# A change to a kernel

A Trainium2 kernel in Tile for eight cores. Each change is traced through the code before it is run; then its result is given, and at the end why.

## The inputs

From the reference program:

~~~python
kernel_name = 'mk_conv_preact_d1_conv_nchw128_15c5c1'
_drawn_inputs = setup_float32
def setup_float32(seed: int = 0):
    np.random.seed(seed)
    _w = jnp.asarray
    def _rec_inputs():
        import jax
        import jax.numpy as jnp
        _gk = jax.random.key(0)
        x = -9.26e-05 + 0.9999 * jax.random.normal(jax.random.fold_in(_gk, 1), (128, 128, 48, 48), jnp.float32)
        return x
    x = _rec_inputs()
    def _L0_conv_setup():
        import jax, jax.numpy as jnp
        import numpy as np
        B, H, W = (128, 48, 48)
        CEN_IN, CEN_OUT, DIR_IN, DIR_OUT, CEN_K, DIR_K = (32, 32, 24, 24, 3, 5)
        C_IN = CEN_IN + 4 * DIR_IN
        def _dwconv(x, k):
            C = x.shape[1]
            return jax.lax.conv_general_dilated(x, k[:, None], window_strides=(1, 1), padding='SAME', dimension_numbers=('NCHW', 'OIHW', 'NCHW'), feature_group_count=C)
        key = jax.random.key(0)
        ks = jax.random.split(key, 8)
        s = 0.1
        return {'x': jax.random.normal(ks[0], (B, C_IN, H, W), dtype=jnp.float32), 'cen_tensor': jax.random.normal(ks[1], (CEN_IN, CEN_K, CEN_K), dtype=jnp.float32) * s, 'dir_tensor': jax.random.normal(ks[2], (DIR_IN, DIR_K), dtype=jnp.float32) * s, 'cen2cen': jax.random.normal(ks[3], (CEN_OUT, CEN_IN), dtype=jnp.float32) * s, 'par2cen': jax.random.normal(ks[4], (CEN_OUT, DIR_IN), dtype=jnp.float32) * s, 'dia2cen': jax.random.normal(ks[5], (CEN_OUT, DIR_IN), dtype=jnp.float32) * s, 'cen2dir': jax.random.normal(ks[6], (DIR_OUT, CEN_IN), dtype=jnp.float32) * s, 'dir2dir': jax.random.normal(ks[7], (DIR_OUT, DIR_IN), dtype=jnp.float32) * s}
    _L0_conv_all = _L0_conv_setup()
    _L0_conv_in = {k: v for k, v in _L0_conv_all.items() if k in ('cen_tensor', 'dir_tensor', 'cen2cen', 'par2cen', 'dia2cen', 'cen2dir', 'dir2dir', )}
    del _L0_conv_all
    return {
        "x": x,
        "L0_conv_cen_tensor": _L0_conv_in["cen_tensor"],
        "L0_conv_dir_tensor": _L0_conv_in["dir_tensor"],
        "L0_conv_cen2cen": _L0_conv_in["cen2cen"],
        "L0_conv_par2cen": _L0_conv_in["par2cen"],
        "L0_conv_dia2cen": _L0_conv_in["dia2cen"],
        "L0_conv_cen2dir": _L0_conv_in["cen2dir"],
        "L0_conv_dir2dir": _L0_conv_in["dir2dir"],
    }
def setup_float32(seed=0):
    import zlib
    import numpy as np
    out = dict(_drawn_inputs(seed))
    spreads = {}
    factors = {}
    for name, (base, spread) in spreads.items():
        noise = np.random.default_rng([zlib.crc32(name.encode()), seed]).standard_normal(out[name].shape)
        drawn = base * np.exp(spread * noise) if base else spread * noise
        out[name] = jnp.asarray(drawn.astype(out[name].dtype))
    for name, factor in factors.items():
        out[name] = (out[name] * factor).astype(out[name].dtype)
    return out
def setup_inputs():
    return {k: jnp.asarray(v).astype(jnp.bfloat16) for k, v in setup_float32(0).items()}
~~~

## The kernel

This version passes the check below.

~~~python
import numpy as np
from concourse import mybir
import concourse.bass as bass
from concourse.expressions import smin, smax
from concourse.libnrt import PhysicalAddress, logical_to_physical_core_id, get_dma_mask_from_physical
bf = mybir.dt.bfloat16
f32 = mybir.dt.float32
ET = mybir.EngineType
AF = mybir.ActivationFunctionType
OP = mybir.AluOpType
HW = 2304
NSLOT = 22
OWN = 3
NBUF = 4
STAG = 3
RING = 3
R1_SLOTS = (0, 1, 2, 3, 4, 6, 8, 10, 12, 14, 16)
ALL_FAR = (0, 4, 5, 6)
def active_sets():
    sets, k = [], 0
    for s in range(NSLOT):
        cores = [0] if s < OWN else []
        cores += [1] if s in R1_SLOTS else []
        cores += [2, 3]
        skip = None
        if s not in ALL_FAR:
            skip = 4 + k % 4
            k += 1
        sets.append(cores + [c for c in (4, 5, 6, 7) if c != skip])
    return sets
ACTIVE = active_sets()
FIRST_IMG = [1 + sum(len(a) for a in ACTIVE[:s]) for s in range(NSLOT + 1)]
assert FIRST_IMG[-1] == 129
def input_shard_spec():
    return {}
def taps():
    c = [(dy, dx) for dy in (-1, 0, 1) for dx in (-1, 0, 1)]
    c.sort(key=lambda t: t != (0, 0))
    lst = [(0, (t[0] + 1) * 3 + t[1] + 1, t[0], t[1]) for t in c]
    dirs = {2: lambda k: (0, k - 2), 3: lambda k: (k - 2, 0), 4: lambda k: (k - 2, k - 2), 1: lambda k: (k - 2, 2 - k)}
    for seg in (2, 3, 4, 1):
        for k in (0, 1, 3, 4, 2):
            lst.append((seg, k) + dirs[seg](k))
    return lst
TAPS = taps()
NT = len(TAPS)
PER = 2 * NT
SEG_C0 = (0, 96, 32, 56, 80)
def image_of(s, core):
    return (FIRST_IMG[s] + ACTIVE[s].index(core)) % 128
def entries(s):
    return [c for c in ACTIVE[s] if c > 0]
def local(ch):
    return ch if ch < 32 else ch - 96 if ch >= 104 else (ch - 32) % 24
def seg_of(ch):
    return 0 if ch < 32 else (2, 3, 4, 1)[(ch - 32) // 24]
def kernel(tc, ins, outs):
    nc = tc.nc
    x = ins["x"]
    out = outs[0]
    ov = out.rearrange("b c h w -> b c (h w)")
    W = {k.replace("L0_conv_", ""): v for k, v in ins.items()}
    pid = nc.sync.partition_id()
    e = np.zeros((32, 8, 128), np.float32)
    for k in range(32):
        e[k, 0, k] = 1
    for j in range(4):
        for k in range(24):
            e[k, 1, 32 + 24 * j + k] = 1
            e[k, 2 + j, 32 + 24 * j + k] = 1
    for q in range(4):
        for k in range(32):
            e[k, 6, 32 * q + k] = 1
            if k < 24:
                e[k, 7, 32 * q + 8 + k] = 1
    consts = nc.inline_tensor(e.astype(mybir.dt.np(bf)))
    fc = np.zeros((128, 128 + 10 + 5), np.float32)
    for ch in range(128):
        for m in range(128):
            if local(ch) // 4 == (m % 32) // 4:
                fc[ch, m] = 0.25
        fc[ch, 128 + 2 * seg_of(ch): 130 + 2 * seg_of(ch)] = 1.0
    for p in range(128):
        l = p % 32
        for s in range(5):
            pad = (s == 1 and l < 8) or (s >= 2 and l >= 24)
            fc[p, 138 + s] = 1.0 if pad else 1e-5
    fcd = nc.inline_tensor(fc)
    with tc.sbuf_pool(name="one", bufs=1) as one, tc.sbuf_pool(name="op", bufs=5) as opool, \
            tc.sbuf_pool(name="sm", bufs=3) as sm, tc.sbuf_pool(name="rv", bufs=1) as rvp, \
            tc.psum_pool(name="cv", bufs=7) as cvp, tc.psum_pool(name="sp", bufs=1) as spp:
        cst = one.tile([32, 8, 128], bf, name="cst")
        fct = one.tile([128, 143], f32, name="fct")
        z = one.tile([32, 7, 4, 32], bf, name="z")
        zt = one.tile([32, 14], bf, name="zt")
        tapv = one.tile([128, 19], f32, name="tapv")
        at = [one.tile([128, 128], bf, name=f"at{s}") for s in range(5)]
        wt = [one.tile([128, 128], bf, name=f"wt{t}") for t in range(NT)]
        raws = [one.tile([128, 5, 16, 48], bf, name=f"raw{k}") for k in range(NBUF)]
        ress = [one.tile([128, HW], bf, name=f"res{k}") for k in range(NBUF)]
        dummy = one.tile([128, 1], f32, name="dummy")
        def load_from(i, b, img):
            raw, res = raws[i % NBUF], ress[i % NBUF]
            if i == 0:
                for h in range(2):
                    src = bass.AP(b.tensor, b.offset + 1152 * h, [[HW, 128], [1, 1152]])
                    nc.sync.dma_start(out=res[:, 1152 * h:1152 * h + 1152], in_=src)
            else:
                nc.sync.dma_start(out=res[:], in_=b.rearrange("b c h w -> (b c) (h w)"))
            if img not in (0, 127):
                for s in (0, 2, 3, 4, 1):
                    src = bass.AP(b.tensor, b.offset + (SEG_C0[s] * HW - 96), [[576, 4], [HW, 32], [1, 768]])
                    dst = raw[:, s].rearrange("p a b -> p (a b)")
                    nc.sync.dma_start(out=dst, in_=src)
                return
            for s0, ns, c0, cs in ((0, 2, 0, 96), (2, 3, 32, 24)):
                for q in range(4):
                    r0, r1 = max(12 * q - 2, 0), min(12 * q + 14, 48)
                    l0 = r0 - (12 * q - 2)
                    n = (r1 - r0) * 48
                    src = bass.AP(b.tensor, b.offset + (c0 * HW + r0 * 48), [[HW, 32], [cs * HW, ns], [1, n]])
                    dst = raw[32 * q:32 * q + 32, s0:s0 + ns, l0:l0 + r1 - r0, :].rearrange("p s a b -> p s (a b)")
                    nc.sync.dma_start(out=dst, in_=src)
        def load(i):
            idx = pid + FIRST_IMG[i]
            for c in range(8):
                if c not in ACTIVE[i]:
                    idx = idx - smin(smax(pid - c, 0), 1)
            load_from(i, x[bass.ds(idx, 1)], None)
        bns = {}
        def bn(i, k):
            if k == 0:
                bns[i] = sm.tile([128, 6, 6], f32, name="bn")
            nc.vector.bn_stats(out=bns[i][:, k], in_=ress[i % NBUF][:, 384 * k:384 * k + 384])
        def aggr(i):
            mv = sm.tile([128, 2], f32, name="mv")
            st = sm.tile([128, 5, 2], f32, name="st")
            nc.vector.bn_aggr(out=mv[:], in_=bns.pop(i)[:].rearrange("p a b -> p (a b)"))
            nc.vector.scalar_tensor_tensor(out=mv[:, 1:2], in0=mv[:, 0:1], scalar=mv[:, 0:1], in1=mv[:, 1:2], op0=OP.mult, op1=OP.add)
            nc.vector.tensor_tensor(out=st[:], in0=fct[:, 128:138].rearrange("p (a b) -> p a b", b=2),
                                    in1=mv[:].unsqueeze(1).broadcast_to([128, 5, 2]), op=OP.mult)
            return st
        def stats_mm(st):
            sp = spp.tile([128, 5, 2], f32, name="sp")
            nc.tensor.matmul(sp[:].rearrange("p a b -> p (a b)"), fct[:, 0:128], st[:].rearrange("p a b -> p (a b)"), start=True, stop=True)
            return sp
        def post1(sp):
            m2 = sm.tile([128, 5], f32, name="m2")
            sd = sm.tile([128, 5], f32, name="sd")
            mean = sm.tile([128, 5], f32, name="mean")
            nc.vector.tensor_copy(out=mean[:], in_=sp[:, :, 0])
            nc.vector.scalar_tensor_tensor(out=m2[:], in0=mean[:], scalar=-1.0, in1=mean[:], op0=OP.mult, op1=OP.mult)
            nc.vector.tensor_tensor(out=m2[:], in0=sp[:, :, 1], in1=m2[:], op=OP.add)
            nc.vector.scalar_tensor_tensor(out=m2[:], in0=m2[:], scalar=0.0, in1=fct[:, 138:143], op0=OP.max, op1=OP.add)
            nc.scalar.sqrt(out=sd[:], in_=m2[:])
            return mean, sd
        def post2(i, mean, sd, order):
            raw = raws[i % NBUF]
            rs = sm.tile([128, 5], f32, name="rs")
            nbias = sm.tile([128, 5], f32, name="nbias")
            nc.vector.reciprocal(out=rs[:], in_=sd[:])
            nc.vector.scalar_tensor_tensor(out=nbias[:], in0=mean[:], scalar=-1.0, in1=rs[:], op0=OP.mult, op1=OP.mult)
            for s, eng in order:
                v = raw[:, s].rearrange("p a b -> p (a b)")
                if eng == "v":
                    nc.vector.tensor_scalar(out=v, in0=v, scalar1=rs[:, s:s + 1], scalar2=nbias[:, s:s + 1], op0=OP.mult, op1=OP.add)
                else:
                    nc.scalar.activation(out=v, in_=v, func=AF.Identity, scale=rs[:, s:s + 1], bias=nbias[:, s:s + 1])
        def setup_dma():
            nc.vector.memset(z[:], 0.0)
            nc.vector.memset(zt[:], 0.0)
            nc.vector.memset(dummy[:], 1.0)
            nc.scalar.dma_start(out=zt[:, 0:9], in_=W["cen_tensor"].rearrange("c a b -> c (a b)"))
            nc.scalar.dma_start(out=zt[0:24, 9:14], in_=W["dir_tensor"][:])
            nc.gpsimd.dma_start(out=cst[:], in_=consts[:])
            for k, nm in enumerate(("cen2cen", "cen2dir", "par2cen", "dir2dir", "dia2cen")):
                o, n = W[nm].shape
                wb = W[nm][:]
                eng = nc.scalar if k < 2 else nc.gpsimd
                eng.dma_start(out=z[0:o, k, :, 0:n], in_=bass.AP(wb.tensor, wb.offset, [[n, o], [0, 4], [1, n]]))
            nc.gpsimd.dma_start(out=fct[:], in_=fcd[:])
            nc.scalar.sqrt(out=dummy[:], in_=dummy[:])
            nc.gpsimd.tensor_copy(out=z[:, 5, :, 8:32], in_=z[:, 3, :, 0:24])
            nc.gpsimd.tensor_copy(out=z[:, 6, :, 8:32], in_=z[:, 4, :, 0:24])
        def setup_w1():
            rep = lambda m: z[:, m].rearrange("p a b -> p (a b)")
            tp = spp.tile([128, 19], f32, name="sp")
            nc.tensor.matmul(tp[:, 0:14], cst[:, 6], zt[:], start=True, stop=True)
            nc.tensor.matmul(tp[:, 14:19], cst[:, 7], zt[:, 9:14], start=True, stop=True)
            nc.scalar.copy(out=tapv[:], in_=tp[:])
            comp = {0: ((0, 0), (1, 1)), 2: ((2, 0), (3, 2)), 3: ((2, 0), (3, 3)), 4: ((4, 0), (3, 4)), 1: ((6, 0), (5, 5))}
            for s in (0, 2, 3, 4, 1):
                ps = cvp.tile([128, 512], f32, name="cv")
                for n, (m, ei) in enumerate(comp[s]):
                    nc.tensor.matmul(ps[:, 0:128], rep(m), cst[:, ei], start=(n == 0), stop=(n == 1))
                nc.scalar.copy(out=at[s][:], in_=ps[:, 0:128])
                if s == 0:
                    tap_weights("a", range(0, 5))
        def tap_weights(eng, ts):
            for t in ts:
                s, k, dy, dx = TAPS[t]
                col = k if s == 0 else (14 + k if s == 1 else 9 + k)
                sc = tapv[:, col:col + 1]
                if eng == "a":
                    nc.scalar.activation(out=wt[t][:], in_=at[s][:], func=AF.Copy, scale=sc)
                else:
                    e = nc.vector if eng == "v" else nc.gpsimd
                    e.tensor_scalar(out=wt[t][:], in0=at[s][:], scalar1=sc, scalar2=None, op0=OP.mult)
        ps_of, o_of = {}, {}
        def step(q, g):
            i, r = divmod(g, PER)
            ch, t = divmod(r, NT)
            raw, res = raws[i % NBUF], ress[i % NBUF]
            if t == 0:
                ps_of[q] = cvp.tile([128, 512], f32, name="cv")
            ps = ps_of[q]
            s, k, dy, dx = TAPS[t]
            ra, rb = 12 * q + 6 * ch, 12 * q + 6 * ch + 6
            a = max(ra, -dy, 0) - ra
            b = min(rb, 48 - dy) - ra
            ca, cb = max(0, -dx), min(48, 48 - dx)
            pv = ps[:, 0:288].rearrange("p (a b) -> p a b", b=48)[:, a:b, ca:cb]
            l = 6 * ch + 2
            rv = raw[32 * q:32 * q + 32, s, l + a + dy:l + b + dy, ca + dx:cb + dx]
            nc.tensor.matmul(pv, wt[t][32 * q:32 * q + 32, :], rv, start=(t == 0), stop=(t == NT - 1))
            if t == NT - 1:
                sl = slice(ra * 48, rb * 48)
                if i == 0:
                    if (i, ch) not in o_of:
                        o_of[(i, ch)] = opool.tile([128, 4, 288], bf, name=f"oh{ch}", bufs=1)
                    ot = o_of[(i, ch)][:, q]
                else:
                    if i not in o_of:
                        o_of[i] = opool.tile([128, HW], bf, name="o")
                    ot = o_of[i][:, sl]
                nc.vector.tensor_tensor(out=ot, in0=ps[:, 0:288], in1=res[:, sl], op=OP.add)
        recv = rvp.tile([128, RING, 7, HW], bf, name="recv")
        def route(arm, core):
            d = logical_to_physical_core_id(arm.logical - arm.logical % 8 + core, 0)
            return dict(pid=PhysicalAddress.from_phys(d, 0).pnc, routing_id=arm.pa.rid,
                        dma_engine_mask=get_dma_mask_from_physical(arm.pa.phys, d))
        def runs(cores):
            out_runs = []
            for c in cores:
                if out_runs and out_runs[-1][-1] == c - 1:
                    out_runs[-1].append(c)
                else:
                    out_runs.append([c])
            return out_runs
        INC = lambda c: 16 if c < 4 else 8
        def exchange(cc, data, half1, credit, s, half=None, fetch=None):
            ents = entries(s)
            b = s % RING
            if half is not None:
                groups = [[c] for c in ents]
            elif s < OWN + 1:
                groups = [[c] for c in ents]
            else:
                groups = runs([c for c in ents if c < 4]) + runs([c for c in ents if c >= 4])
            w = slice(None) if half is None else slice(half * 1152, half * 1152 + 1152)
            for arm in tc.SwitchCoreId([ET.Pool, ET.SP], n=128):
                r = arm.logical % 8
                if fetch is not None and r in ACTIVE[fetch]:
                    img = image_of(fetch, r)
                    load_from(fetch, x[img:img + 1], img)
                if r == 0:
                    hv = lambda img: ov[img].rearrange("c (q k n) -> c k q n", q=4, k=2)[:, half]
                    if half is not None:
                        for q in range(4):
                            nc.sync.dma_start(out=hv(image_of(s, 0))[:, q], in_=o_of[(0, half)][:, q])
                    elif s < OWN:
                        nc.sync.dma_start(out=ov[image_of(s, 0)], in_=o_of[s][:])
                    cc.wait_entry_barrier(synchronizes=[])
                    for g in groups:
                        n = len(g)
                        for c in g:
                            sem = (half1 if half else data[b])[c - 1]
                            cc.wait_inc(sem, INC(c), acquire=[recv[:, b, c - 1, w]])
                        img = image_of(s, g[0])
                        if [image_of(s, c) for c in g] != list(range(img, img + n)):
                            for c in g:
                                nc.sync.dma_start(out=ov[image_of(s, c)], in_=recv[:, b, c - 1])
                        elif half is not None:
                            nc.sync.dma_start(out=hv(img), in_=recv[:, b, g[0] - 1, w].rearrange("p (q n) -> p q n", q=4))
                        else:
                            nc.sync.dma_start(out=ov[img:img + n].rearrange("b c f -> c b f"), in_=recv[:, b, g[0] - 1:g[0] - 1 + n])
                    if half != 0:
                        for c in ents:
                            if any(c in ACTIVE[s2] for s2 in range(s + RING, NSLOT, RING)):
                                cc.remote_sem_update(credit[b], **route(arm, c), release=[recv[:, b, c - 1]])
                elif r in ents:
                    if any(r in ACTIVE[s2] for s2 in range(s - RING, -1, -RING)):
                        cc.wait_inc(credit[b], INC(r), block_collective=True)
                    sem = (half1 if half else data[b])[r - 1]
                    src = o_of[s][:] if half is None else o_of[(0, half)][:].rearrange("p a b -> p (a b)")
                    cc.remote_dma(recv[:, b, r - 1, w], src, remote_sem=sem, **route(arm, 0))
                else:
                    cc.wait_entry_barrier(synchronizes=[])
        STEADY = ((0, "v"), (2, "a"), (3, "a"), (4, "a"), (1, "a"))
        FIRST = ((0, "v"), (2, "a"), (3, "v"), (4, "a"), (1, "v"))
        N = NSLOT
        with tc.manual_schedule(engines={ET.PE, ET.DVE, ET.Activation, ET.Pool}), \
                tc.collective(replica_groups=[list(range(8))], shared_outs=[recv[:]], sems=8 * RING + 7,
                              alternate_barrier_sems=True) as cc:
            sems = list(cc.sems)
            data = [sems[7 * b:7 * b + 7] for b in range(RING)]
            half1 = sems[7 * RING:7 * RING + 7]
            credit = sems[7 * RING + 7:]
            send = lambda s, half=None, fetch=None: exchange(cc, data, half1, credit, s, half, fetch if fetch is not None and fetch < N else None)
            setup_dma()
            load(0)
            load(1)
            load(2)
            setup_w1()
            for k in range(6):
                bn(0, k)
            st = aggr(0)
            tap_weights("p", range(19, NT))
            tap_weights("a", range(5, 9))
            tap_weights("v", range(9, 13))
            nc.gpsimd.memset(ress[3][:], 0.0)
            nc.gpsimd.memset(raws[3][:], 0.0)
            ms = post1(stats_mm(st))
            post2(0, *ms, FIRST)
            tap_weights("v", range(13, 19))
            BN_AT = (9, 12, 15, 18, 21, 24)
            for t in range(PER * N + 3 * STAG):
                i, r = divmod(t, PER)
                if i < N:
                    if i + 1 < N:
                        if r in BN_AT:
                            bn(i + 1, BN_AT.index(r))
                        if r == 27:
                            st = aggr(i + 1)
                        if r == 38:
                            ms = post1(stats_mm(st))
                        if r == 44:
                            post2(i + 1, *ms, STEADY)
                for q in range(4):
                    g = t - STAG * q
                    if 0 <= g < PER * N:
                        step(q, g)
                if t == NT + 3 * STAG:
                    send(0, 0, 3)
                if r == 10 and i >= 1:
                    send(i - 1, 1 if i == 1 else None, i + 3)
            send(N - 1)
~~~

## The check

Each version is built for the chip and then run in the instruction-level simulator with its race detector on. The run must end, and the outputs must be finite and agree with the reference within bounds. A version can fail by a data race, a semaphore race, a deadlock, NaN or inf, wrong values, a read of memory that it has not written, or a refusal by the build. The simulator fills memory that was never written with NaN and refuses most reads of bytes that still belong to an earlier tile. Tile gives a tile its slot at its first write; tiles of one tag take their slots in the order in which the code first writes them, while other ready work may be reordered; a deadlock over slots is found when the kernel is built.

## Change 1, to the kernel above

~~~diff
--- before.py
+++ after.py
@@ -99,19 +99,19 @@
         raws = [one.tile([128, 5, 16, 48], bf, name=f"raw{k}") for k in range(NBUF)]
         ress = [one.tile([128, HW], bf, name=f"res{k}") for k in range(NBUF)]
         dummy = one.tile([128, 1], f32, name="dummy")
-        def load_from(i, b, img):
+        def load_from(eng, i, b, img):
             raw, res = raws[i % NBUF], ress[i % NBUF]
             if i == 0:
                 for h in range(2):
                     src = bass.AP(b.tensor, b.offset + 1152 * h, [[HW, 128], [1, 1152]])
-                    nc.sync.dma_start(out=res[:, 1152 * h:1152 * h + 1152], in_=src)
+                    eng.dma_start(out=res[:, 1152 * h:1152 * h + 1152], in_=src)
             else:
-                nc.sync.dma_start(out=res[:], in_=b.rearrange("b c h w -> (b c) (h w)"))
+                eng.dma_start(out=res[:], in_=b.rearrange("b c h w -> (b c) (h w)"))
             if img not in (0, 127):
                 for s in (0, 2, 3, 4, 1):
                     src = bass.AP(b.tensor, b.offset + (SEG_C0[s] * HW - 96), [[576, 4], [HW, 32], [1, 768]])
                     dst = raw[:, s].rearrange("p a b -> p (a b)")
-                    nc.sync.dma_start(out=dst, in_=src)
+                    eng.dma_start(out=dst, in_=src)
                 return
             for s0, ns, c0, cs in ((0, 2, 0, 96), (2, 3, 32, 24)):
                 for q in range(4):
@@ -120,13 +120,13 @@
                     n = (r1 - r0) * 48
                     src = bass.AP(b.tensor, b.offset + (c0 * HW + r0 * 48), [[HW, 32], [cs * HW, ns], [1, n]])
                     dst = raw[32 * q:32 * q + 32, s0:s0 + ns, l0:l0 + r1 - r0, :].rearrange("p s a b -> p s (a b)")
-                    nc.sync.dma_start(out=dst, in_=src)
+                    eng.dma_start(out=dst, in_=src)
         def load(i):
             idx = pid + FIRST_IMG[i]
             for c in range(8):
                 if c not in ACTIVE[i]:
                     idx = idx - smin(smax(pid - c, 0), 1)
-            load_from(i, x[bass.ds(idx, 1)], None)
+            load_from(nc.sync, i, x[bass.ds(idx, 1)], None)
         bns = {}
         def bn(i, k):
             if k == 0:
@@ -234,6 +234,7 @@
                         o_of[i] = opool.tile([128, HW], bf, name="o")
                     ot = o_of[i][:, sl]
                 nc.vector.tensor_tensor(out=ot, in0=ps[:, 0:288], in1=res[:, sl], op=OP.add)
+        spare = one.tile([128, 1], bf, name="spare")
         recv = rvp.tile([128, RING, 7, HW], bf, name="recv")
         def route(arm, core):
             d = logical_to_physical_core_id(arm.logical - arm.logical % 8 + core, 0)
@@ -248,6 +249,7 @@
                     out_runs.append([c])
             return out_runs
         INC = lambda c: 16 if c < 4 else 8
+        CREDIT = 2
         def exchange(cc, data, half1, credit, s, half=None, fetch=None):
             ents = entries(s)
             b = s % RING
@@ -262,7 +264,7 @@
                 r = arm.logical % 8
                 if fetch is not None and r in ACTIVE[fetch]:
                     img = image_of(fetch, r)
-                    load_from(fetch, x[img:img + 1], img)
+                    load_from(nc.gpsimd, fetch, x[img:img + 1], img)
                 if r == 0:
                     hv = lambda img: ov[img].rearrange("c (q k n) -> c k q n", q=4, k=2)[:, half]
                     if half is not None:
@@ -284,23 +286,25 @@
                             nc.sync.dma_start(out=hv(img), in_=recv[:, b, g[0] - 1, w].rearrange("p (q n) -> p q n", q=4))
                         else:
                             nc.sync.dma_start(out=ov[img:img + n].rearrange("b c f -> c b f"), in_=recv[:, b, g[0] - 1:g[0] - 1 + n])
-                    if half != 0:
-                        for c in ents:
-                            if any(c in ACTIVE[s2] for s2 in range(s + RING, NSLOT, RING)):
-                                cc.remote_sem_update(credit[b], **route(arm, c), release=[recv[:, b, c - 1]])
+                    if s >= RING:
+                        cc.wait_inc(credit[b], CREDIT, acquire=[spare[:]])
+                    if half != 0 and s + RING < NSLOT:
+                        cc.remote_sem_update_broadcast(credit[b], release=[recv[:, b]])
                 elif r in ents:
-                    if any(r in ACTIVE[s2] for s2 in range(s - RING, -1, -RING)):
-                        cc.wait_inc(credit[b], INC(r), block_collective=True)
+                    if s >= RING:
+                        cc.wait_inc(credit[b], CREDIT, block_collective=True)
                     sem = (half1 if half else data[b])[r - 1]
                     src = o_of[s][:] if half is None else o_of[(0, half)][:].rearrange("p a b -> p (a b)")
                     cc.remote_dma(recv[:, b, r - 1, w], src, remote_sem=sem, **route(arm, 0))
                 else:
                     cc.wait_entry_barrier(synchronizes=[])
+                    if s >= RING:
+                        cc.wait_inc(credit[b], CREDIT, acquire=[spare[:]])
         STEADY = ((0, "v"), (2, "a"), (3, "a"), (4, "a"), (1, "a"))
         FIRST = ((0, "v"), (2, "a"), (3, "v"), (4, "a"), (1, "v"))
         N = NSLOT
         with tc.manual_schedule(engines={ET.PE, ET.DVE, ET.Activation, ET.Pool}), \
-                tc.collective(replica_groups=[list(range(8))], shared_outs=[recv[:]], sems=8 * RING + 7,
+                tc.collective(replica_groups=[list(range(8))], shared_outs=[recv[:], spare[:]], sems=8 * RING + 7,
                               alternate_barrier_sems=True) as cc:
             sems = list(cc.sems)
             data = [sems[7 * b:7 * b + 7] for b in range(RING)]
~~~

### Trace

1. The hunks in order.
- `load_from` gains `eng`; every `nc.sync.dma_start` in it becomes `eng.dma_start` (`raws`, `ress`).
- `load(i)` passes `nc.sync`.
- `spare`, [128, 1] bf16, joins pool `one`.
- `CREDIT = 2`.
- The fetch in each arm passes `nc.gpsimd`.
- Core 0: per-core `remote_sem_update` becomes one `remote_sem_update_broadcast(credit[b], release=[recv[:, b]])`, preceded by a wait for `s >= RING`.
- Senders wait `CREDIT` for every `s >= RING`.
- Idle cores gain the same wait, after `wait_entry_barrier`.
- `shared_outs` gains `spare[:]`.

2. Do the moved loads stay legal and ordered? Each moves bf16 HBM to bf16 SBUF without cast or transpose, which the Pool queue allows. The image bounds are unchanged: image 0 and image 127 take the clipped path, the others read from 96 elements below their segment. At i = 1, r = 10, `send(0, 1, 4)` loads slot 4 into `raws[0]`. The last step of image 0 for q = 3 is at t = 57 + 9 = 66, and the send is at t = 68, after it in trace order. Tile sees those reads of `raws[0]` and `ress[0]` and emits the waits. The first fetch, `send(0, 0, 3)` at t = 38, writes `raws[3]` and `ress[3]`, which Pool memsets earlier; a DMA after a memset of the same tile is again a tracked dependency.

3. Can a Pool queue that blocks on such a load close a cycle? The fetch stands before the collective instructions of the same exchange. It waits on matmuls and VectorE adds of an image already traced. Those wait on earlier loads, and on `o` slots: five of them, freed once exchange i has sent. At image i the exchange of i - 1 is issued, so at most a few are live. On core 0 the data wait for s needs senders to have passed credit s - 3, which core 0 issues in an earlier exchange. No cycle is visible here.

4. Is the new memory fine? `spare` costs one small allocation. The large users are `recv` 3·7·4608 = 96768 bytes, `raws` 30720, `ress` 18432, `o` 23040, `oh0`/`oh1` 4608, `wt` 7424; together 180992, and the remainder is a few KiB. That is far below about 208 KiB. `spare` is read by no compute instruction; it appears only in `acquire` and `shared_outs`, so no unwritten byte reaches an output.

5. Do credit counts balance? Broadcasts run for `half != 0 and s + RING < NSLOT`, so s = 0 (half 1 only), 1, ..., 18: nineteen. Waits run on every core for s = 3..21: nineteen. For b = 0 the broadcasts are s = 0, 3, ..., 18 and the waits are s = 3, 6, ..., 21, seven each; b = 1 and b = 2 have six each. The totals agree provided a broadcast adds 2 on each of the eight cores, core 0 included. The builder's code for the broadcast is not printed; 16 split among 8 fits the constant.

6. Is `recv` still protected? Core 0's broadcast releases `recv[:, b]`, so it follows the SP stores out of that slot. A sender at s + 3 waits for that credit before `remote_dma`. At s = 3 core 4, for instance, waits 2 from broadcast 0 and then writes `recv[:, 0, 3]`. That data path is ordered.

7. Can two broadcasts meet one wait? The removed code sent credit to c only when c was in `ents`, after core 0 had received c's data for that slot. A core's next credit on the same semaphore thus always followed that core's previous wait: wait, data, core 0's data wait, next credit. The new code raises `credit[b]` on all cores, active or not.

8. Take b = 0, s = 3. The skips are k = 0, 1, 2 for s = 1, 2, 3, giving cores 4, 5, 6. So `entries(3)` is [1, 2, 3, 4, 5, 7], and core 6 takes the `else` arm: `cc.wait_entry_barrier(synchronizes=[])`, then `cc.wait_inc(credit[b], CREDIT, acquire=[spare[:]])`. That wait is meant for broadcast 0.
Core 0 in exchange 3 passes the entry barrier, waits data from 1, 2, 3, 4, 5 and 7, waits its own credit of 2, then issues broadcast 3 on the same `credit[0]`. None of those waits depends on core 6 having done its credit wait.

9. Does core 0's own credit wait close this? It shows that broadcast 0 landed on core 0's semaphore. The Trainium skill's page on DMA states that an increment is the sum of writes from engines that finish independently, and that nothing orders DMAs across the engines. Core 0's copy arriving says nothing about core 6's copy.

10. Does the entry barrier close it? Core 6's readiness must be given no later than the barrier that it itself waits for, and the credit wait stands after that barrier in the arm. Core 0 needs only that readiness. Broadcast 3 is issued inside exchange 3, before core 0 enters exchange 4.

11. The consequence on core 6: `credit[0]` may stand at 4, or at 2 made of one increment from broadcast 0 and one from broadcast 3, when the wait at s = 3 runs. The wait for 2 can be met by different increments. The DMA page warns of this case, where two DMAs in flight share one semaphore. Core 6 does nothing with `recv` at s = 3, so values need not suffer, but the wait itself is ambiguous.

12. Does it recur? At s = 5 core 1 is idle (5 is not in `R1_SLOTS`) and waits `credit[2]` while core 0 can issue broadcast 5 on it. The same holds for the skipped core of most later slots up to s = 18. At s = 6 all seven are senders, so that trip is ordered.

13. Forecast. Space, buffers, totals and `recv` reuse close. The fault met first is expected at s = 3 on core 6: broadcast 3 on `credit[0]` is not ordered after the wait for broadcast 0. It holds on every schedule as a missing order, while wrong values or a hang would need particular timing. The uncertainty is what the unprinted broadcast and barrier add in order. A semaphore race is forecast.

Verdict before the run: it fails with a semaphore race (chance of passing: 30 in 100).

### Result

The version passed the check.

## Why change 1 passed

A near version failed with a semaphore race:

~~~text
concourse.bass_interp.WorkerRaceCondition: Worker process crashed during simulation: 7 (exit code 1)
Worker 7 raised bass_rust.SemaphoreRace: Pool (I-37417) waits for semaphore $129 collective_28_88 >= 2, which can be met by core 0 (I-1645) (incremented it to 2) and also by core 0 (I-5535) (incremented it to 4): on hardware the wait may pass after either.
~~~

From that version to this one:

~~~diff
--- before.py
+++ after.py
@@ -235,4 +235,5 @@
                     ot = o_of[i][:, sl]
                 nc.vector.tensor_tensor(out=ot, in0=ps[:, 0:288], in1=res[:, sl], op=OP.add)
+        spare = one.tile([128, 1], bf, name="spare")
         recv = rvp.tile([128, RING, 7, HW], bf, name="recv")
         def route(arm, core):
@@ -286,4 +287,6 @@
                         else:
                             nc.sync.dma_start(out=ov[img:img + n].rearrange("b c f -> c b f"), in_=recv[:, b, g[0] - 1:g[0] - 1 + n])
+                    if s >= RING:
+                        cc.wait_inc(credit[b], CREDIT, acquire=[spare[:]])
                     if half != 0 and s + RING < NSLOT:
                         cc.remote_sem_update_broadcast(credit[b], release=[recv[:, b]])
@@ -294,13 +297,13 @@
                     src = o_of[s][:] if half is None else o_of[(0, half)][:].rearrange("p a b -> p (a b)")
                     cc.remote_dma(recv[:, b, r - 1, w], src, remote_sem=sem, **route(arm, 0))
-                elif s >= RING:
-                    cc.wait_inc(credit[b], CREDIT, block_collective=True)
                 else:
                     cc.wait_entry_barrier(synchronizes=[])
+                    if s >= RING:
+                        cc.wait_inc(credit[b], CREDIT, acquire=[spare[:]])
         STEADY = ((0, "v"), (2, "a"), (3, "a"), (4, "a"), (1, "a"))
         FIRST = ((0, "v"), (2, "a"), (3, "v"), (4, "a"), (1, "v"))
         N = NSLOT
         with tc.manual_schedule(engines={ET.PE, ET.DVE, ET.Activation, ET.Pool}), \
-                tc.collective(replica_groups=[list(range(8))], shared_outs=[recv[:]], sems=8 * RING + 7,
+                tc.collective(replica_groups=[list(range(8))], shared_outs=[recv[:], spare[:]], sems=8 * RING + 7,
                               alternate_barrier_sems=True) as cc:
             sems = list(cc.sems)
~~~

The weakest place is a core that sits a slot out. `remote_sem_update_broadcast(credit[b], release=[recv[:, b]])` raises `credit[b]` there too, and nothing that core sends holds core 0 back.

The rule comes from the settled tool facts: a plain `wait_inc` only announces a count. Later uses of its `acquire=` buffer wait, while `block_collective=True` makes a real Pool wait. In `cc.wait_inc(credit[b], CREDIT, acquire=[spare[:]])` the buffer is `spare`, which no compute instruction or DMA reads or writes, so none waits there for the count.

Core 6, idle at s = 3, next really waits on `credit[0]` at s = 6, for 4. Broadcast 6 needs core 6's data, sent after that wait. Counts left over are awaited at kernel end as totals: 14 on `credit[0]`, 12 on each of the others, met only by the last broadcast. Core 0's added line is likewise only an announcement.

The near version's idle arm ran `cc.wait_inc(credit[b], CREDIT, block_collective=True)`. Its message names a Pool wait for 2 that core 0's increments to 2 and to 4 can both meet. That fits core 6 at s = 3 (broadcasts 0 and 3). The message names no slot, but "Worker 7" is core 6.

On a chip. No chip run of this version is shown, and a pass in the simulator leaves that open.

The trace in hindsight. Step 8 went wrong. It quoted `cc.wait_inc(credit[b], CREDIT, acquire=[spare[:]])` and took it as a wait that core 6 executes; steps 10 to 13 rest on that. Step 4 had already noted that `spare` is read by no compute instruction, and step 8 did not use it. The printed contrast between `acquire=[spare[:]]` in the idle arm and `block_collective=True` in the sender arm, with a one-column tile made only to be acquired, pointed to a declaration without a dependent.

Step 9 likewise treats core 0's line as a wait before the broadcast; it holds nothing. Its remark that core 0's copy proves nothing about core 6's stands but has no bearing here.

Step 7's asymmetry is real, and the near version's fault is that the next broadcast is ordered neither after an idle core's wait, as step 8 has it, nor after the increments which that wait counted. Step 10's barrier argument does not carry over as written: for s >= RING the near version's idle arm had no `wait_entry_barrier`. Step 12's slots are idle as stated, but no wait runs in them. The counts in step 5 and the bytes in step 4 recount correctly, but step 5's "Waits run on every core" is false: they run on senders only, and on core 0 and idle cores the counts are only announced.

To carry over. When a credit becomes a broadcast that also reaches idle cores, check for each idle-core `wait_inc` whether it executes (`block_collective=True`) or only announces a count for its `acquire=` buffer. Then check that the next executed wait on that semaphore precedes data which the next broadcast needs, or that the next broadcast is ordered after the increments which that wait counts.
